# A change to a kernel

A Trainium2 kernel in raw Bass for eight cores. Each change is traced through the code before it is run; then its result is given, and at the end why.

## The inputs

From the reference program:

~~~python
kernel_name = 'mk_sandwich_d1_jaxref_1024_4cd6b0'
def setup_inputs(seed: int = 0):
    np.random.seed(seed)
    _w = jnp.asarray
    def _L0_attn_setup():
        import jax, jax.numpy as jnp
        import numpy as np
        B, N, QD = (4, 4096, 1024)
        HEADS, DIM_HEAD = (8, 64)
        HID = HEADS * DIM_HEAD
        SCALE = DIM_HEAD ** (-0.5)
        key = jax.random.key(seed)
        ks = jax.random.split(key, 6)
        s_in = 1.0 / np.sqrt(QD)
        s_h = 1.0 / np.sqrt(HID)
        return {'x': jax.random.normal(ks[0], (B, N, QD), dtype=jnp.float32), 'Wq': jax.random.uniform(ks[1], (QD, HID), jnp.float32, -s_in, s_in), 'Wk': jax.random.uniform(ks[2], (QD, HID), jnp.float32, -s_in, s_in), 'Wv': jax.random.uniform(ks[3], (QD, HID), jnp.float32, -s_in, s_in), 'Wo': jax.random.uniform(ks[4], (HID, QD), jnp.float32, -s_h, s_h), 'bo': jax.random.uniform(ks[5], (QD,), jnp.float32, -s_h, s_h)}
    _L0_attn_in = _L0_attn_setup()
    def _L0_ffn_setup():
        import jax, jax.numpy as jnp
        import numpy as np
        TOP_K = 2
        key = jax.random.key(seed)
        ks = jax.random.split(key, 8)
        B, S, D = (2, 2048, 1024)
        N_r, N_s = (16, 2)
        u = jax.random.normal(ks[0], (B, S, D), dtype=jnp.float32)
        centroids = jax.random.normal(ks[1], (N_r, D), dtype=jnp.float32)
        expert_biases = jnp.zeros((N_r,), dtype=jnp.float32)
        Wr = jax.random.normal(ks[2], (N_r, D, D), dtype=jnp.float32) * (1.0 / np.sqrt(D))
        br = jax.random.normal(ks[3], (N_r, D), dtype=jnp.float32) * 0.01
        Ws = jax.random.normal(ks[4], (N_s, D, D), dtype=jnp.float32) * (1.0 / np.sqrt(D))
        bs = jax.random.normal(ks[5], (N_s, D), dtype=jnp.float32) * 0.01
        return {'u': u, 'centroids': centroids, 'expert_biases': expert_biases, 'Wr': Wr, 'br': br, 'Ws': Ws, 'bs': bs}
    _L0_ffn_in = _L0_ffn_setup()
    _d = {
        "L0_attn_x": _L0_attn_in["x"],
        "L0_attn_Wq": _L0_attn_in["Wq"],
        "L0_attn_Wk": _L0_attn_in["Wk"],
        "L0_attn_Wv": _L0_attn_in["Wv"],
        "L0_attn_Wo": _L0_attn_in["Wo"],
        "L0_attn_bo": _L0_attn_in["bo"],
        "L0_ffn_centroids": _L0_ffn_in["centroids"],
        "L0_ffn_expert_biases": _L0_ffn_in["expert_biases"],
        "L0_ffn_Wr": _L0_ffn_in["Wr"],
        "L0_ffn_br": _L0_ffn_in["br"],
        "L0_ffn_Ws": _L0_ffn_in["Ws"],
        "L0_ffn_bs": _L0_ffn_in["bs"],
    }
    _x0 = _d["L0_attn_x"]
    _d["L0_attn_x"] = jax.random.normal(jax.random.fold_in(jax.random.key(seed), 1), (8, 4096, 1024), dtype=_x0.dtype)
    del _x0
    return _d
~~~

## The kernel

This version passes the check below. Parts that the changes do not touch are left out, as marked.

~~~python
from contextlib import contextmanager
import numpy as np
import ml_dtypes
import concourse.bass as bass
import concourse.mybir as mybir
from concourse.bass_utils import run_bass_kernel_spmd
F32 = mybir.dt.float32
BF16 = mybir.dt.bfloat16
U32 = mybir.dt.uint32
I32 = mybir.dt.int32
AF = mybir.ActivationFunctionType
ALU = mybir.AluOpType
AX = mybir.AxisListType
N_CORES = 8
NTOK = 4096
D = 1024
P = 128
NT = NTOK // P
# ... lines 19 to 23 left out
NE = 16
NSH = 2
EPS = 1e-5
CAP = NTOK // P
SURE = 2 * NTOK // P
NSLOT = 2 * NTOK // P + NE - 1
# ... lines 30 to 35 stand in the diff
WSZ = 8 * D
HALF = WSZ // 2
class Queues:
    def __init__(self):
        self.lists = {k: [] for k in "PVAGS"}
        self.count = {}
        self.token = {}
        self.sem = {}
        self.seen = {}
        self.now = None
    def own(self, eng, fn):
        self.lists[eng].append((fn, None, 0))
    def put(self, eng, key, fn, chan=None, n=1):
        chan, step = (chan, 16 * n) if chan else (eng, 1)
        self.count[chan] = self.count.get(chan, 0) + step
        assert key not in self.token, key
        self.token[key] = (chan, self.count[chan])
        self.lists[eng].append((fn, chan, step))
    def wait(self, e, *key):
        chan, value = self.token[key]
        mark = (self.now, chan)
        if self.seen.get(mark, 0) < value:
            self.seen[mark] = value
            e.wait_ge(self.sem[chan], value)
    def emit(self, eng, e):
        self.now = eng
        for fn, chan, step in self.lists[eng]:
# ... lines 63 to 65 left out
            if chan != eng:
                for one in done:
                    one.then_inc(self.sem[chan], 16)
            else:
                if done is not None:
                    done.then_inc(self.sem[chan], 1)
@contextmanager
def from_table(nc, e, prefix, tab, row, cols):
    first = nc.next_id()
    regs = [e.alloc_register(f"row{row}_{c}_{first}") for c, _ in cols]
    for reg, (c, _) in zip(regs, cols):
        e.reg_load(reg, tab[row:row + 1, c:c + 1])
    yield [(reg, e.snap(reg, donate=True).with_bounds(min_val=0, max_val=m)) for reg, (_, m) in zip(regs, cols)]
    for reg in regs:
        e.free_register(reg)
    for n in range(first, nc.next_id()):
        try:
            tmp = nc.lookup_reg(f"{prefix}_tmp_{n}")
        except ValueError:
            continue
        e.free_register(bass.RegisterHandle(name=tmp.name, engine=tmp.engine))
def build_nc():
    nc = bass.Bass("TRN2", target_bir_lowering=False)
    def ext(name, shape, dt=F32):
        return nc.dram_tensor(name, shape, dt, kind="ExternalInput").ap()
# ... lines 91 to 98 left out
    wr = ext("wr", [NE, P, WSZ])
    ws = ext("ws", [NSH, P, WSZ])
# ... lines 101 to 107 stand in the diff
    wbf = internal("wbf", [NE + 1, P, WSZ], BF16)
    xd = internal("xd", [NE * NTOK, D], BF16)
    yr = internal("yr", [NSLOT * P, D], F32)
    gtd = internal("gtd", [NE + NSH, NTOK], BF16)
    size = 212736
    base, _ = nc.bump_sbuf(size, "left", align_bytes=128)
    AT = nc.alloc_sbuf_tensor_at
    def at(name, shape, dt, off):
        return AT(name, shape, dt, offset=base + off)
    XH = 0
    WB = 131072
# ... lines 119 to 122 left out
    def const(name, shape, dt):
        n = int(np.prod(shape[1:])) * (2 if dt == BF16 else 4)
        t = at(name, shape, dt, cur[0])
        cur[0] += (n + 31) // 32 * 32
        return t
    sq = const("sq", [P, 4 * P], BF16)
    eye = sq[:, 0:P]
    upper = sq[:, P:2 * P]
    ones = sq[:, 2 * P:3 * P]
# ... lines 132 to 144 stand in the diff
    gate = const("gate", [P, 2 * NT], F32)
    cA = const("cA", [P, NT], F32)
    nm2 = const("nm2", [P, NT], F32)
# ... lines 148 to 155 stand in the diff
    rs = [const(f"rs{i}", [P, 4], F32) for i in range(2)]
# ... lines 157 to 168 left out
    s4 = const("s4", [P, 64], F32)
    mx = const("mx", [P, 32], F32)
# ... lines 171 to 183 left out
    TM = (cur[0] + 127) // 128 * 128
# ... lines 185 to 211 left out
    ub = [at(f"ub{i}", [P, D], BF16, (WB + 16384 if i < 8 else TM + 4096 - 16384) + i * 2048) for i in range(NU)]
    uT = [at(f"uT{i}", [P, D], BF16, TM + i * 2048) for i in range(2)]
# ... lines 214 to 227 stand in the diff
    brx = at("brx", [NE + NSH, D], BF16, RO)
    assert TM + 17408 <= size, (TM, size)
# ... lines 230 to 237 left out
    Q = Queues()
    put, wait = Q.put, Q.wait
# ... lines 240 to 255 left out
    def setup():
# ... lines 257 to 265 left out
        put("G", ("wk",), lambda e: (wait(e, "X", 0), [e.dma_start(out=wkb[:], in_=wk[:])])[-1], "d_wk")
        put("G", ("wv",), lambda e: (wait(e, "X", 3), [e.dma_start(out=wvb[:], in_=wv[:])])[-1], "d_wv")
        put("G", ("wq",), lambda e: (wait(e, "wk"), [e.dma_start(out=wqb[:], in_=wq[:])])[-1], "d_wq")
# ... lines 269 to 279 left out
    def X(t):
        def f(e):
            if t >= RES + 4:
                wait(e, "H", t - 4)
            if t >= 8:
                wait(e, "X", t - 8)
# ... lines 286 to 289 left out
    def ST(t):
        g, i = divmod(t, 4)
        def f(e):
            wait(e, "X", t)
# ... lines 294 to 315 left out
        def f(e):
            wait(e, "RS", g)
            if t >= 2:
                wait(e, "TH", t - 2)
            return e.tensor_scalar(hb[t % 2][:], xt(t)[:], ag[g % 2][:, 2 * i:2 * i + 1],
                                   rs[g % 2][:, i:i + 1], ALU.subtract, ALU.mult)
        put("V", ("H", t), f)
    def TH(t):
        key = ("TH", t)
# ... lines 325 to 337 left out
        def f(e):
            wait(e, "TH", t)
            if g >= 2:
                wait(e, "Q", 4 * (g - 2) + 3)
            o = hT[g % 2][:].rearrange("p (k n) -> p k n", k=8)[:, :, i * P:(i + 1) * P]
            return e.copy(o, pT[rT.bank(("TH", t))][:].rearrange("p (k n) -> p k n", k=8))
        put("A", ("EH", t), f)
    def K(g, c):
        key = ("K", g, c)
# ... lines 347 to 391 left out
        def f(e):
            wait(e, "TK", g, 3)
            if g >= 1:
                wait(e, "E", g - 1)
            return e.copy(ek[h][:], pK[h])
# ... lines 397 to 399 left out
        key = ("V", t)
# ... lines 401 to 412 left out
        def f(e):
            wait(e, "V", t)
            if t >= 4:
                wait(e, "E", t // 4 - 1)
            return e.copy(vb[t % 4][:], pm[rM.bank(("V", t))])
        put("A", ("EV", t), f)
    def E(g):
        key = ("E", g)
# ... lines 421 to 435 left out
        def f(e):
            wait(e, "DK", g)
            wait(e, "EU", g - 1)
            return e.activation(alk[:], dmk[:], AF.Exp)
# ... lines 440 to 465 left out
        key = ("Q", t)
# ... lines 467 to 491 left out
        def f(e):
            wait(e, "QS", t)
            if t >= 2:
                wait(e, "QN", t - 2)
            return e.activation(qe[t % 2][:], qs[t % 2][:], AF.Exp)
        put("A", ("QE", t), f)
    def QR(t):
        def f(e):
            wait(e, "QE", t)
            if t >= 2:
                wait(e, "QN", t - 2)
            e.tensor_reduce(qsm[t % 2][:].rearrange("p (h o) -> p h o", o=1), heads(qe[t % 2][:]), AX.X, ALU.add)
            e.drain()
            return e.reciprocal(rq[t % 2][:], qsm[t % 2][:])
        put("V", ("QR", t), f)
    def QN(t):
        def f(e):
            wait(e, "QR", t)
            if t >= 2:
                wait(e, "TQ", t - 2)
            return e.tensor_tensor(heads(qn[t % 2][:]), heads(qe[t % 2][:]), over(rq[t % 2][:]), ALU.mult)
        put("G", ("QN", t), f)
    def TQ(t):
        key = ("TQ", t)
        rT.take(key, ("EQ", t))
        def f(e):
            wait(e, "QN", t)
            rT.free(e, key)
            for c in range(4):
                m = e.transpose(pT[rT.bank(key)][:, c * P:(c + 1) * P], qn[t % 2][:, c * P:(c + 1) * P], eye)
            return m
        put("P", key, f)
    def EQ(t):
        def f(e):
            wait(e, "TQ", t)
            return e.copy(qT[t][:], pT[rT.bank(("TQ", t))][:, 0:512])
# ... lines 528 to 551 left out
        def f(e):
            if q >= 4:
                wait(e, "PS", q - 4)
            return [e.dma_start(out=stg[q % 4][:], in_=wr[n][:, c])]
# ... lines 556 to 558 left out
        def f(e):
            wait(e, "PL", q)
            return [e.dma_start(out=wbf[n][:, c], in_=stg[q % 4][:])]
# ... lines 562 to 565 left out
    def first_pass():
# ... lines 567 to 573 left out
        for g in range(NG):
# ... lines 575 to 629 left out
            V(t[1])
# ... lines 631 to 647 stand in the diff
            EV(t[2])
            EK(g, 0)
            EK(g, 1)
# ... lines 651 to 672 stand in the diff
            QS(t[1])
            QR(t[0])
# ... lines 675 to 685 stand in the diff
                TC()
# ... lines 687 to 714 left out
    def TC():
        key = ("TC",)
        rT.take(key, ("EC",))
        def tc(e):
            wait(e, "EU", NG - 1)
# ... lines 720 to 724 left out
        put("V", ("EC",), lambda e: (wait(e, "TC"), e.tensor_copy(ctxT[:], pT[rT.bank(key)][:, 0:512]))[-1])
# ... lines 726 to 767 left out
    def X2(t):
        def f(e):
            wait(e, "Q", NT - 1)
# ... lines 771 to 806 left out
        def f(e):
            wait(e, "S1", t)
            if t >= 2:
                wait(e, "Y", t - 2)
            e.activation(lv[t % 2][:, 0:1], ag[t % 2][:, 1:2], AF.Ln, bias=epsc[:])
            e.drain()
            return e.activation(rs[t % 2][:, 0:1], lv[t % 2][:, 0:1], AF.Exp, scale=-0.5)
# ... lines 814 to 844 left out
        def f(e):
            wait(e, "SQ", t)
            if t % 2:
                return e.tensor_scalar(un(t)[:], xh[t][:], nm2[:, t:t + 1], rs2[:, t:t + 1], ALU.add, ALU.mult)
            e.drain()
            return e.activation(un(t)[:], xh[t][:], AF.Identity, bias=nr2[:, t:t + 1], scale=rs2[:, t:t + 1])
        put("V" if t % 2 else "A", ("U", t), f)
    def TU(t):
        key = ("TU", t)
        rT.take(key, ("EU2", t))
        def f(e):
            wait(e, "U", t)
            rT.free(e, key)
            for k in range(8):
                m = e.transpose(pT[rT.bank(key)][:, k * P:(k + 1) * P], un(t)[:, k * P:(k + 1) * P], eye)
            return m
        put("P", key, f)
    def EU2(t):
        def f(e):
            wait(e, "TU", t)
            if t >= 2:
                wait(e, "SC", t - 2)
            return e.copy(uT[t % 2][:], pT[rT.bank(("TU", t))][:])
# ... lines 868 to 919 left out
        def f(e):
            wait(e, "RA", b)
            if b >= 1:
                wait(e, "RW", b - 1)
            n = 17 * BATCHES[b][1]
            return e.activation(e4[:, 0:n], d4[:, 0:n], AF.Exp)
# ... lines 926 to 928 left out
        before = BATCHES[b - 1][1] if b else 4
# ... lines 930 to 976 left out
        def f(e):
            wait(e, "RB", b)
            if b >= 1:
                wait(e, "RC", b - 1)
            e.matmul(counts(b), upper, M4[:, 0:n], start=True, stop=False)
            return e.matmul(counts(b), ones, Mc[:, 0:n], start=False, stop=True)
        put("P", ("RK", b), f)
    def TG(b):
        key = ("TG", b)
        rT.take(key, ("EG", b))
        def f(e):
            wait(e, "RW", b)
            rT.free(e, key)
            for i in range(BATCHES[b][1]):
                m = e.transpose(pT[rT.bank(key)][0:NE, i * P:(i + 1) * P], Gb[:, i * 16:(i + 1) * 16], eye)
            return m
# ... lines 993 to 995 left out
        def f(e):
            wait(e, "TG", b)
            if b >= 1:
                wait(e, "GD", b - 1)
            return e.copy(gts[:, 0:w * P], pT[rT.bank(("TG", b))][0:NE, 0:w * P])
# ... lines 1001 to 1022 left out
    def SCAT(b, part=None):
        t0, w = BATCHES[b]
        def f(e):
# ... lines 1026 to 1031 left out
            else:
                wait(e, "S1", min(NT - 1, t0 + w + 5 + part))
# ... lines 1034 to 1043 left out
    def second_pass():
        plan = {}
        for b, (t0, w) in enumerate(BATCHES):
            done = t0 + w + 3
            late = b >= NB - 3
            steps = (0, 1, 1, 2) if b == NB - 3 else (0, 0, 0, 1) if late else (0, 1, 2, 3)
# ... lines 1050 to 1055 stand in the diff
                for i in range(w):
                    plan.setdefault(done + 2 + i, []).append((SCAT, b, i))
        for s in range(NT + 4):
# ... lines 1059 to 1089 left out
            q, odd = divmod(s, 2)
            if 24 + q < 4 * len(PRE):
                if odd:
                    PS(24 + q)
                else:
# ... lines 1095 to 1106 stand in the diff
            wait(e, "RC", NB - 2)
            w = BATCHES[-1][1]
            return e.matmul(n16p, ones, Mc[:, 16 * w:16 * (w + 1)], start=True, stop=True)
# ... lines 1110 to 1123 stand in the diff
            wait(e, "RX", NB - 1)
            dr = e.drain
# ... lines 1126 to 1134 left out
            dr()
            e.scalar_tensor_tensor(B, T, float(P), A, ALU.mult, ALU.is_le)
# ... lines 1137 to 1210 stand in the diff
            if n == 0:
                wait(e, "GD", NB - 1)
                wait(e, "TG", NB - 1)
                e.tensor_copy(yf[:], pos[:])
                e.drain()
            for c in range(4 * n, 4 * n + 4):
                e.tensor_scalar(rt1[:], eall[:], float(c), off[:, c:c + 1], ALU.is_equal, ALU.mult)
                e.drain()
                m = e.tensor_tensor(yf[:], yf[:], rt1[:], ALU.add)
                e.drain()
# ... lines 1221 to 1249 stand in the diff
        with e.Else():
            with e.If_eq(buf, 1):
# ... lines 1252 to 1267 stand in the diff
                for q in range(4 * len(PRE) - 4, 4 * len(PRE)):
# ... lines 1269 to 1278 stand in the diff
        with e.If_ne(buf, 3):
            dma().then_inc(sem, 16)
        with e.Else():
            e.nop().then_inc(sem, 16)
# ... lines 1283 to 1294 stand in the diff
            with from_table(nc, e, "SP", tabi, j, cols) as regs:
                def dma():
                    rows = xb[bass.ds(regs[0][1], 1), :, :].rearrange("a p d -> (a p) d")
                    return e.dma_start(out=xs[j % 4][:], in_=rows)
                if j < SURE:
                    dma().then_inc(Q.sem[f"d_xl{j % 4}"], 16)
                else:
                    unless_last(e, regs[1][0], Q.sem[f"d_xl{j % 4}"], dma)
# ... lines 1303 to 1305 left out
        key = ("TX2", j)
        rT.take(key, ("EX", j))
        def f(e):
            wait(e, "XL", j)
            rT.free(e, key)
            for k in range(8):
                m = e.transpose(pT[rT.bank(key)][:, k * P:(k + 1) * P], xs[j % 4][:, k * P:(k + 1) * P], eye)
            return m
        put("P", key, f)
# ... lines 1315 to 1321 stand in the diff
            if j >= SURE:
                wait(e, "EX", j - 2)
            b = pT[rT.bank(("TX2", j))]
            if j % 2:
# ... lines 1326 to 1345 stand in the diff
                    m = e.matmul(pa[j % 2][:, o * 512:(o + 1) * 512], xsT[j % 2][:, k * P:(k + 1) * P],
                                 wfull[:, c:c + 512], start=(k == 0), stop=(k == 7))
                m.then_inc(Q.sem["P"], 1)
# ... lines 1349 to 1355 stand in the diff
                    with e.If_eq(buf, 1):
                        both(e, 1, first)
# ... lines 1358 to 1362 left out
    def EO(j, o):
# ... lines 1364 to 1372 stand in the diff
                wait(e, "EO", j - 3, o)
            s = slice(o * 512, (o + 1) * 512)
            if o == 0:
# ... lines 1376 to 1399 stand in the diff
    def PASS(j):
        def f(e):
            if not passed:
                seen = dict(Q.seen)
            else:
                seen = passed[0][2]
            reg = e.alloc_register(f"pass{j}")
            e.reg_load(reg, tabi[j:j + 1, 0:1])
            for o in range(2):
                wait(e, "EO", j - 2, o)
# ... lines 1410 to 1413 left out
    def PASSED():
        def f(e):
            total = Q.token[("MM2", NSLOT - 1)][1]
            while passed:
                j, branch, seen, reg = passed.pop()
                branch.__exit__(None, None, None)
                with e.Else():
                    e.matmul(pa[j % 2][:, 0:P], eye, eye, start=True, stop=True).then_inc(
                        Q.sem["P"], total - skipped_from[j])
                e.free_register(reg)
            Q.seen.clear()
            Q.seen.update(seen)
# ... lines 1426 to 1437 stand in the diff
        EX(0)
        for j in range(NSLOT):
            if j >= SURE:
                skipped_from[j] = Q.count["P"]
# ... lines 1442 to 1451 stand in the diff
            if j == 1:
# ... lines 1453 to 1456 left out
                YP(j - 5)
# ... lines 1458 to 1467 stand in the diff
            wait(e, "YP", 3)
# ... lines 1469 to 1471 left out
    def slots_done(e):
        wait(e, "MM2", NSLOT - 1)
    def GT(c):
        def f(e):
            if c == 0:
                wait(e, "GD", NB - 1)
# ... lines 1478 to 1483 left out
    def UR(t):
        def f(e):
            if t >= 4:
                wait(e, "SH", t - 4)
# ... lines 1488 to 1493 stand in the diff
                wait(e, "NR")
# ... lines 1495 to 1497 left out
    def TS(t):
        key = ("TS", t)
        rT.take(key, ("ES", t))
        def f(e):
            wait(e, "UR", t)
            rT.free(e, key)
            for k in range(8):
                m = e.transpose(pT[rT.bank(key)][:, k * P:(k + 1) * P], ub2[t % 4][:, k * P:(k + 1) * P], eye)
            return m
        put("P", key, f)
    def ES(t):
        def f(e):
            wait(e, "TS", t)
            if t == 0:
                slots_done(e)
            if t >= 2:
                wait(e, "SH", t - 2)
            return e.activation(uT2[t % 2][:], pT[rT.bank(("TS", t))][:], AF.Copy, scale=0.5)
        put("A", ("ES", t), f)
    def SH(t):
# ... lines 1518 to 1524 stand in the diff
                wait(e, "EO", NSLOT - 1, 1)
# ... lines 1526 to 1529 left out
            for o in range(2):
                b = pa[t % 2][:, o * 512:(o + 1) * 512]
                e.matmul(b, gtx[t // 8 % 2][:, t % 8 * P:(t % 8 + 1) * P], brx[:, o * 512:(o + 1) * 512],
                         start=True, stop=False)
# ... lines 1534 to 1540 stand in the diff
    def RG(t, k):
# ... lines 1542 to 1596 left out
        def f(e):
            wait(e, "BF", t)
            if t >= 2:
                wait(e, "OUT", t - 2)
            return e.activation(zo[t % 2][:], xh[t][:], AF.Identity, bias=fb[t % 2][:, 0:1])
# ... lines 1602 to 1612 left out
    def last_pass():
# ... lines 1614 to 1627 left out
        for s in range(NT + 2):
# ... lines 1629 to 1635 left out
            if s in (9, 17):
# ... lines 1637 to 1648 stand in the diff
        def end(e):
# ... lines 1650 to 1656 left out
        def f(e):
            wait(e, "set")
            return e.memset(hv[:], 0.5)
# ... lines 1660 to 1667 left out
    tables()
# ... lines 1669 to 1675 stand in the diff
    with nc.Block() as block:
        @block.sync
        def _(e):
            Q.emit("S", e)
        @block.gpsimd
        def _(e):
# ... lines 1682 to 1686 left out
        def _(e):
            Q.emit("P", e)
        @block.vector
        def _(e):
            Q.emit("V", e)
        @block.scalar
        def _(e):
# ... lines 1694 to 1707 stand in the diff
    return cst, sq.astype(ml_dtypes.bfloat16)
def kernel(L0_attn_x, L0_attn_Wq, L0_attn_Wk, L0_attn_Wv, L0_attn_Wo,
# ... lines 1710 to 1720 left out
    cst, sq = constants()
# ... lines 1722 to 1740 left out
~~~

## The check

Each version is built for the chip and then run in the instruction-level simulator with its race detector on. The run must end, and the outputs must be finite and agree with the reference within bounds. A version can fail by a data race, a semaphore race, a deadlock, NaN or inf, wrong values, a read of memory that it has not written, or a refusal by the build. The simulator fills memory that was never written with NaN and refuses most reads of bytes that still belong to an earlier tile. The race detector takes semaphore waits and drains, with what follows from them, as order. Queue order serves between TensorE's matmuls and transposes, except in the row-tile case below; on another engine it does not order a compute instruction's write after an earlier compute instruction's read, whatever the distance. It also counts as data races, when nothing orders them, two engines on one PSUM bank and 32-partition quadrant, reads included; two matmuls from different row tiles of one tiling mode into one bank and quadrant; and two Pool instructions in which different Q7 cores both read or both write the same 16 partitions, the cores being counted from each operand's start partition. A wait on an engine's compute instruction covers its earlier compute instructions. Most reads of SBUF or PSUM bytes last written under another tensor's name are refused, padding included.

## Change 1, to the kernel above

~~~diff
--- before.py
+++ after.py
@@ -30,6 +30,8 @@
 NU = 13
 RES = 13
 PRE = (1, 2, 4, 6, 8, 10, 12, 14)
+VISIT = 4
+NEAR = 8
 BATCHES = [(4 * b, 4) for b in range(7)] + [(28, 2), (30, 2)]
 NB = len(BATCHES)
 QTR = 2 * D
@@ -101,7 +103,7 @@
     brr = ext("brr", [NE, D])
     bss = ext("bss", [NSH, D])
     sq_in = ext("sq_in", [P, 4 * P], BF16)
-    cst_in = ext("cst_in", [P, 80])
+    cst_in = ext("cst_in", [P, 96])
     out = nc.dram_tensor("out", [NTOK, D], F32, kind="ExternalOutput").ap()
     def internal(name, shape, dt):
         return nc.dram_tensor(name, shape, dt, kind="Internal").ap()
@@ -132,13 +134,13 @@
     rows3 = sq[:, 3 * P:4 * P]
     ct = const("ct", [P, 8 * NE], BF16)
     ebr = const("ebr", [P, NE], F32)
-    cst = const("cst", [P, 80], F32)
+    cst = const("cst", [P, 96], F32)
     iota16 = cst[:, 0:16]
     ebase = cst[:, 16:32]
     thr32 = cst[:, 32:64]
-    thr5 = cst[:, 64:69]
-    pcol = cst[:, 69:70]
-    prep = cst[:, 71:80]
+    odd = cst[:, 64:80]
+    pcol = cst[:, 80:81]
+    prep = cst[:, 81:90]
     ones16 = const("ones16", [P, 16], F32)
     epsc = const("epsc", [P, 1], F32)
     pos = const("pos", [P, 2 * NT], U32)
@@ -148,8 +150,8 @@
     rs2 = const("rs2", [P, NT], F32)
     nr2 = const("nr2", [P, NT], F32)
     eall = const("eall", [P, 2 * NT], F32)
-    zidx = const("zidx", [P, NE], U32)
-    tabi = const("tabi", [P, 6], I32)
+    zidx = const("zidx", [P, NE + 1], U32)
+    tabi = const("tabi", [P, 8], I32)
     bn = [const(f"bn{i}", [P, 12], F32) for i in range(2)]
     ag = [const(f"ag{i}", [P, 8], F32) for i in range(2)]
     lv = [const(f"lv{i}", [P, 4], F32) for i in range(2)]
@@ -214,14 +216,14 @@
     gts = at("gts", [NE, 512], BF16, TM + 16384)
     ypos = at("ypos", [P, 2 * NT], U32, TM + 16384)
     yf = at("yf", [P, 2 * NT], F32, TM + 16640)
-    zero = at("zero", [P, D], BF16, WB + 32768)
+    zero = at("zero", [P, D], BF16, TM + 14336)
     wfull = at("wfull", [P, 3 * WSZ], BF16, WB)
     xs = [at(f"xs{i}", [P, D], BF16, V8 + i * 2048) for i in range(4)]
     xsT = [at(f"xsT{i}", [P, D], BF16, TM + i * 2048) for i in range(2)]
     ro = [at(f"ro{i}", [P, D], F32, TM + 4096 + i * 4096) for i in range(3)]
-    rr = [at(f"rr{i}", [P, D], F32, WB + (i * 4096 if i < 4 else 32768)) for i in range(5)]
-    zo = [at(f"zo{i}", [P, D], F32, WB + 36864 + i * 4096) for i in range(2)]
-    uT2 = [at(f"uT2_{i}", [P, D], BF16, WB + 45056 + i * 2048) for i in range(2)]
+    rr = [at(f"rr{i}", [P, D], F32, WB + i * 4096) for i in range(5)]
+    zo = [at(f"zo{i}", [P, D], F32, WB + 20480 + i * 4096) for i in range(2)]
+    uT2 = [at(f"uT2_{i}", [P, D], BF16, WB + 28672 + i * 2048) for i in range(2)]
     gtx = [at(f"gtx{i}", [NE + NSH, NTOK // 4], BF16, V8 + i * 2048) for i in range(2)]
     acc = [at(f"acc{i}", [P, D], F32, TM + i * 4096) for i in range(3)]
     ub2 = [at(f"ub2_{i}", [P, D], BF16, (V8 + 4096 if i < 2 else TM + 8192) + i * 2048) for i in range(4)]
@@ -631,17 +633,14 @@
             TK(g, 2)
             if n:
                 H(n[1])
-                TH(n[0])
             X4(g, 1)
-            if n:
-                EH(n[0])
             EV(t[1])
             V(t[2])
             TK(g, 3)
             if n:
-                TH(n[1])
+                TH(n[0])
                 H(n[2])
-                EH(n[1])
+                EH(n[0])
             X4(g, 2)
             if g == NG - 1:
                 WO()
@@ -651,22 +650,24 @@
             PL(3 * g + 2)
             V(t[3])
             if n:
-                TH(n[2])
+                TH(n[1])
                 H(n[3])
-                EH(n[2])
+                EH(n[1])
             X4(g, 3)
             EV(t[3])
             PS(3 * g + 1)
             QQ(t[0])
             if n:
-                TH(n[3])
-                EH(n[3])
+                TH(n[2])
+                EH(n[2])
             else:
                 E(g)
             QS(t[0])
             QE(t[0])
             QQ(t[1])
             if n:
+                TH(n[3])
+                EH(n[3])
                 E(g)
             else:
                 EU(g)
@@ -675,11 +676,11 @@
             QN(t[0])
             QE(t[1])
             QQ(t[2])
-            if n:
-                EU(g)
             QS(t[2])
             QR(t[1])
             QN(t[1])
+            if n:
+                EU(g)
             if not n:
                 TQ(t[0])
                 EQ(t[0])
@@ -1050,6 +1051,9 @@
             for one, i in zip((RA, RB, RC, RW), steps):
                 if one is not RW or b < NB - 1:
                     plan.setdefault(done + i, []).append((one, b))
+            if b == NB - 1:
+                plan[done].append((ZZ,))
+                plan[done].append((LD0, 2))
             if late:
                 plan[done + steps[2]].append((SCAT, b))
             else:
@@ -1095,12 +1099,13 @@
                     PL(24 + q)
             if s == 20:
                 LD0(0)
-                ZZ()
+            if s == NT - 1:
+                LD0(1)
     def ZZ():
         def zz(e):
-            wait(e, "W", 17)
+            wait(e, "W", NT - 1)
             return e.memset(zero[:], 0.0)
-        put("V", ("ZZ",), zz)
+        put("G", ("ZZ",), zz)
     def tables():
         def cn(e):
             wait(e, "RB", NB - 1)
@@ -1110,14 +1115,15 @@
         put("P", ("CN",), cn)
         n16 = s4[:, 0:16]
         T = s4[:, 16:32]
-        S = s4[:, 32:48]
         A = s4[:, 48:64]
         B = d4[:, 0:16]
         off = d4[:, 16:32]
         tmp = d4[:, 32:48]
-        sc = [mx[:, i:i + 1] for i in range(24)]
-        big = xsT[0][:].bitcast(F32)
-        tf = at("tf", [P, 8], F32, TM + 15488)
+        sc = [mx[:, i:i + 1] for i in range(32)]
+        big = xsT[1][:].bitcast(F32)
+        wk16 = [big[:, 16 * i:16 * i + 16] for i in range(20)]
+        hc = big[:, 320:337]
+        tf = big[:, 352:360]
         def zx(e):
             wait(e, "CN")
             wait(e, "SC", NT - 1)
@@ -1137,74 +1143,118 @@
             dr()
             e.scalar_tensor_tensor(tmp, B, float(2 * NE * NTOK), tmp, ALU.mult, ALU.add)
             dr()
-            return e.tensor_copy(zidx[:], tmp)
+            return e.tensor_copy(zidx[:, 0:1], tmp[:, 0:1])
         put("V", ("ZX",), zx)
-        def tb(e):
+        one, oth, Tx, key, TI = wk16[0:5]
+        def total(e, out, a, b, col):
+            e.scalar_tensor_tensor(out, a, 1.0, b, ALU.mult, ALU.mult, accum_out=col)
+        def zy(e):
             wait(e, "ZX")
             dr = e.drain
-            e.tensor_tensor_scan(S, ones16[:], T, 0.0, ALU.mult, ALU.add)
-            dr()
-            e.tensor_scalar(sc[21], S[:, 15:16], -1.0, pcol, ALU.add, ALU.min)
-            e.tensor_scalar(sc[22], S[:, 15:16], -1.0, pcol, ALU.add, ALU.is_ge)
-            dr()
-            e.tensor_tensor(S, S, T, ALU.subtract)
-            e.tensor_scalar(sc[18], sc[22], -3.0, 3.0, ALU.mult, ALU.add)
-            e.tensor_scalar(sc[23], sc[21], -1.0, None, ALU.add)
-            dr()
-            e.tensor_scalar(A, S, sc[21], None, ALU.is_le)
-            e.tensor_scalar(B, S, sc[23], None, ALU.is_le)
-            e.tensor_scalar(tmp, iota16, -float(NTOK), None, ALU.mult)
-            dr()
-            e.reduce_sum(sc[0], A, axis=AX.X)
-            e.reduce_sum(sc[1], B, axis=AX.X)
-            e.scalar_tensor_tensor(off, S, float(P), tmp, ALU.mult, ALU.add)
-            dr()
-            e.tensor_tensor(tmp, A, S, ALU.mult)
-            dr()
-            e.reduce_max(sc[2], tmp, axis=AX.X)
-            e.tensor_scalar(sc[3], sc[0], -1.0, None, ALU.add)
-            e.tensor_tensor(sc[5], sc[0], sc[1], ALU.subtract)
-            dr()
-            e.tensor_tensor(sc[4], sc[21], sc[2], ALU.subtract)
-            e.tensor_tensor(sc[6], sc[5], sc[22], ALU.mult)
-            e.tensor_scalar(sc[7], sc[0], 15.0, None, ALU.is_le)
-            e.tensor_scalar(sc[16], sc[0], 1.0, 16.0, ALU.add, ALU.min)
-            dr()
-            e.tensor_scalar(tf[:, 5:6], sc[3], float(CAP), sc[4], ALU.mult, ALU.add)
-            e.tensor_tensor(sc[14], sc[6], sc[7], ALU.mult)
-            e.tensor_tensor(tf[:, 1:2], sc[6], sc[0], ALU.mult)
-            e.tensor_scalar(A[:, 0:5], thr5, sc[3], None, ALU.is_le)
-            e.tensor_scalar(B[:, 0:5], thr5, sc[16], None, ALU.is_le)
-            dr()
-            e.reduce_sum(sc[10], A[:, 0:5], axis=AX.X)
-            e.reduce_sum(sc[11], B[:, 0:5], axis=AX.X)
-            e.tensor_tensor(sc[19], sc[14], sc[16], ALU.mult)
-            dr()
-            e.tensor_scalar(sc[12], sc[10], -3.0, sc[3], ALU.mult, ALU.add)
-            e.tensor_scalar(tf[:, 3:4], sc[11], -3.0, sc[16], ALU.mult, ALU.add)
-            e.tensor_scalar(A[:, 0:9], prep, sc[19], None, ALU.is_equal)
-            dr()
-            e.reduce_sum(sc[20], A[:, 0:9], axis=AX.X)
-            dr()
-            e.tensor_scalar(tf[:, 0:1], sc[12], sc[18], 3.0, ALU.add, ALU.min)
-            e.tensor_tensor(tf[:, 4:5], sc[20], sc[19], ALU.mult)
-            dr()
-            e.tensor_tensor(tf[:, 2:3], sc[19], tf[:, 4:5], ALU.subtract)
-            dr()
-            return e.tensor_copy(tabi[:], tf[:, 0:6])
+            e.tensor_tensor_scan(TI, ones16[:], T, 0.0, ALU.mult, ALU.add)
+            e.scalar_tensor_tensor(key, T, 16.0, iota16, ALU.mult, ALU.add)
+            e.tensor_scalar(wk16[5], iota16, -float(NTOK), None, ALU.mult)
+            dr()
+            e.reduce_max(sc[0], key[:, 3:16], axis=AX.X)
+            e.tensor_tensor(Tx, TI, T, ALU.subtract)
+            dr()
+            e.tensor_scalar(one, key, sc[0], None, ALU.is_equal)
+            e.scalar_tensor_tensor(off, Tx, float(P), wk16[5], ALU.mult, ALU.add)
+            dr()
+            total(e, wk16[6], one, tmp, sc[1])
+            e.scalar_tensor_tensor(wk16[7], one, float(2 * NE * NTOK), tmp, ALU.mult, ALU.add)
+            total(e, wk16[8], one, iota16, sc[2])
+            total(e, wk16[9], one, T, sc[3])
+            total(e, wk16[10], one, Tx, sc[4])
+            e.tensor_scalar(oth, one, -1.0, 1.0, ALU.mult, ALU.add)
+            dr()
+            e.tensor_copy(zidx[:, 1:16], wk16[7][:, 1:16])
+            return e.tensor_copy(zidx[:, 16:17], sc[1])
+        put("V", ("ZY",), zy)
+        def tb(e):
+            wait(e, "ZY")
+            dr = e.drain
+            big_id, big_n, big_tx, total_n = sc[2], sc[3], sc[4], TI[:, 15:16]
+            own, g, pi, E, Sx, gt, v1, w, w1, tgt, buf, G, F, J, I = wk16[5:20]
+            jm, dummy = sc[5], sc[6]
+            e.memset(hc[:, 0:3], 0.0)
+            e.tensor_tensor(own, T, oth, ALU.mult)
+            e.tensor_scalar(g, T, -1.0, float(VISIT), ALU.mult, ALU.add)
+            e.tensor_scalar(gt, iota16, big_id, None, ALU.is_gt)
+            e.scalar_tensor_tensor(w1, iota16, big_id, iota16, ALU.is_gt, ALU.subtract)
+            e.tensor_scalar(jm, total_n, -1.0, pcol, ALU.add, ALU.min)
+            e.tensor_scalar(dummy, total_n, pcol, None, ALU.is_le)
+            dr()
+            e.tensor_tensor_scan(pi, ones16[:], own, 0.0, ALU.mult, ALU.add)
+            e.scalar_tensor_tensor(g, g, 0.0, oth, ALU.max, ALU.mult)
+            e.tensor_scalar(w, w1, -1.0, 2.0, ALU.mult, ALU.add)
+            e.tensor_scalar(v1, w1, -1.0, 1.0, ALU.mult, ALU.add)
+            e.tensor_tensor(buf, odd, gt, ALU.is_equal)
+            dr()
+            e.tensor_tensor_scan(hc[:, 3:17], ones16[:, 0:14], g[:, 2:16], 0.0, ALU.mult, ALU.add)
+            e.scalar_tensor_tensor(w1, w, big_id, w, ALU.is_ge, ALU.add)
+            e.tensor_scalar(buf, buf, -1.0, 2.0, ALU.mult, ALU.add)
+            dr()
+            e.tensor_scalar(hc[:, 3:17], hc[:, 3:17], big_n, None, ALU.min)
+            e.scalar_tensor_tensor(tgt, w, 15.5, w1, ALU.is_lt, ALU.mult)
+            e.tensor_tensor(buf, buf, oth, ALU.mult)
+            dr()
+            e.tensor_tensor(E, pi, hc[:, 0:16], ALU.add)
+            e.tensor_copy(tgt[:, 0:1], big_id)
+            e.memset(buf[:, 0:1], 0.0)
+            dr()
+            e.tensor_tensor(Sx, E, own, ALU.subtract)
+            e.tensor_scalar(F, E, jm, None, ALU.is_le)
+            e.scalar_tensor_tensor(J, E, pcol, oth, ALU.is_equal, ALU.mult)
+            dr()
+            e.scalar_tensor_tensor(I, Sx, jm, F, ALU.is_le, ALU.subtract)
+            total(e, gt, F, own, sc[7])
+            total(e, w, J, tgt, sc[8])
+            total(e, g, J, buf, tf[:, 3:4])
+            dr()
+            e.reduce_sum(sc[9], I, axis=AX.X)
+            total(e, w1, I, iota16, sc[10])
+            total(e, pi, I, Sx, sc[11])
+            total(e, G, I, Tx, sc[12])
+            total(e, F, I, buf, sc[13])
+            total(e, J, I, v1, sc[14])
+            e.tensor_scalar(g[:, 0:9], prep, sc[8], None, ALU.is_equal)
+            dr()
+            last = sc[15]
+            e.tensor_scalar(last, sc[9], -1.0, 1.0, ALU.mult, ALU.add)
+            e.tensor_tensor(sc[16], jm, sc[11], ALU.subtract)
+            e.reduce_sum(sc[17], g[:, 0:9], axis=AX.X)
+            e.tensor_tensor(sc[18], pcol, dummy, ALU.mult)
+            e.tensor_scalar(sc[19], dummy, 3.0, None, ALU.mult)
+            dr()
+            e.tensor_tensor(sc[20], last, sc[7], ALU.mult)
+            e.scalar_tensor_tensor(sc[21], last, big_id, sc[10], ALU.mult, ALU.add)
+            e.scalar_tensor_tensor(sc[22], last, big_tx, sc[12], ALU.mult, ALU.add)
+            e.scalar_tensor_tensor(sc[23], last, float(NE), sc[14], ALU.mult, ALU.add)
+            e.tensor_copy(tf[:, 4:5], sc[17])
+            e.tensor_copy(tf[:, 2:3], sc[8])
+            e.tensor_tensor(tf[:, 0:1], sc[13], sc[19], ALU.max)
+            dr()
+            e.tensor_tensor(sc[24], sc[16], sc[20], ALU.subtract)
+            dr()
+            e.scalar_tensor_tensor(tf[:, 1:2], sc[24], 0.0, sc[23], ALU.is_equal, ALU.mult)
+            e.scalar_tensor_tensor(tf[:, 5:6], sc[21], float(CAP), sc[24], ALU.mult, ALU.add)
+            e.scalar_tensor_tensor(tf[:, 6:7], sc[22], sc[24], sc[18], ALU.add, ALU.max)
+            dr()
+            return e.tensor_copy(tabi[:, 0:7], tf[:, 0:7])
         put("V", ("TB",), tb)
     def ZF(n):
         def f(e):
             wait(e, "ZX")
             wait(e, "ZZ")
-            if n == 1:
+            if n:
                 wait(e, "TB")
-            if n >= 8:
+            if 8 <= n < NE:
                 wait(e, "ZF", n - 8)
             return [e.indirect_dma_start(
                 out=xd[:], out_offset=bass.IndirectOffsetOnAxis(ap=zidx[:, n:n + 1], axis=0),
                 in_=zero[:], in_offset=None, bounds_check=last_row[0], oob_is_err=False)]
-        put("G", ("ZF", n), f, f"d_zf{n % 8}")
+        put("G", ("ZF", n), f, f"d_zf{n % 8 if n < NE else 8}")
     def YP(n):
         off = d4[:, 16:32]
         def f(e):
@@ -1221,29 +1271,25 @@
             return m if n < 3 else e.tensor_copy(ypos[:], yf[:])
         put("V", ("YP", n), f)
     def LD0(n):
+        b = (0, 2, 1)[n]
         def f(e):
             if n == 0:
                 wait(e, "W", 15)
             if n == 1:
+                wait(e, "W", NT - 1)
+            if n == 2:
                 wait(e, "SCAT", batch_of[NT - 6])
                 wait(e, "TU", NT - 6)
-            if n == 2:
-                wait(e, "W", NT - 1)
-                for k in range(NE - 8, NE):
-                    wait(e, "ZF", k)
             if n:
                 for q in range(4 * n - 4, 4 * n):
                     wait(e, "PS", q)
-            return [e.dma_start(out=wfull[:, n * WSZ + h * QTR:n * WSZ + (h + 1) * QTR],
+            return [e.dma_start(out=wfull[:, b * WSZ + h * QTR:b * WSZ + (h + 1) * QTR],
                                 in_=(wbf if n else wr)[n][:, h * QTR:(h + 1) * QTR]) for h in range(4)]
-        put("G", ("LD0", n), f, f"d_v{n}" if n else "d_w0", 4)
-    def loads_until(n):
-        kind = [m for m in range(NE + 1) if (m in PRE or m == NE) == (n in PRE or n == NE)]
-        return sum(m <= n and m % 3 == n % 3 for m in kind)
-    def fetch(e, b, src, chan, part):
+        put("G", ("LD0", n), f, f"d_w{b}", 4)
+    def fetch(e, b, src, part):
         for h in part:
             e.dma_start(out=wfull[:, b * WSZ + h * QTR:b * WSZ + (h + 1) * QTR],
-                        in_=src[:, h * QTR:(h + 1) * QTR]).then_inc(Q.sem[f"{chan}{b}"], 16)
+                        in_=src[:, h * QTR:(h + 1) * QTR]).then_inc(Q.sem[f"d_w{b}"], 16)
     def by_buffer(e, buf, one):
         with e.If_eq(buf, 0):
             one(0)
@@ -1252,16 +1298,7 @@
                 one(1)
             with e.Else():
                 one(2)
-    def WL(j, h):
-        def f(e):
-            wait(e, "TB")
-            wait(e, "MM2", j - 1)
-            with from_table(nc, e, "Pool", tabi, j, ((2, NE - 1), (3, 2))) as ((reg, val), (buf, _)):
-                with e.If_ne(reg, 0):
-                    src = wr[bass.ds(val, 1), :, :].rearrange("a p c -> (a p) c")
-                    by_buffer(e, buf, lambda b: fetch(e, b, src, "d_w", (2 * h, 2 * h + 1)))
-        Q.own("G", f)
-    def WH(j):
+    def WL(j):
         def f(e):
             if j == 1:
                 wait(e, "TB")
@@ -1269,10 +1306,17 @@
                     wait(e, "PS", q)
                 wait(e, "WSO", NG - 1)
             wait(e, "MM2", j - 1)
-            with from_table(nc, e, "Pool", tabi, j, ((4, NE), (3, 2))) as ((reg, val), (buf, _)):
-                with e.If_ne(reg, 0):
-                    src = wbf[bass.ds(val, 1), :, :].rearrange("a p c -> (a p) c")
-                    by_buffer(e, buf, lambda b: fetch(e, b, src, "d_v", range(4)))
+            def load(src, most):
+                with from_table(nc, e, "Pool", tabi, j, ((2, most), (3, 2))) as ((_, val), (buf, _)):
+                    weights = src[bass.ds(val, 1), :, :].rearrange("a p c -> (a p) c")
+                    by_buffer(e, buf, lambda b: fetch(e, b, weights, range(4)))
+            with from_table(nc, e, "Pool", tabi, j, ((2, NE),)) as ((some, _),):
+                with e.If_ne(some, 0):
+                    with from_table(nc, e, "Pool", tabi, j, ((4, 1),)) as ((prepared, _),):
+                        with e.If_eq(prepared, 0):
+                            load(wr, NE - 1)
+                        with e.Else():
+                            load(wbf, NE)
         Q.own("G", f)
     xb = xd.rearrange("(b p) d -> b p d", p=P)
     def unless_last(e, buf, sem, dma):
@@ -1283,12 +1327,15 @@
     def XL(j):
         def f(e):
             if j == 0:
-                wait(e, "TB")
                 wait(e, "W", NT - 1)
                 wait(e, "SCAT", NB - 2)
                 wait(e, "SCAT", NB - 1)
+                wait(e, "ZF", 0)
+                return [e.dma_start(out=xs[0][:], in_=xd[0:P, :])]
+            wait(e, "TB")
+            wait(e, "ZF", NE)
             if j < NE:
-                wait(e, "ZF", j)
+                wait(e, "ZF", min(j + 1, NE - 1))
             if j >= 4:
                 wait(e, "TX2", j - 4)
             cols = ((5, NE * CAP - 1), (0, 3)) if j >= SURE else ((5, NE * CAP - 1),)
@@ -1315,7 +1362,9 @@
     def EX(j):
         def f(e):
             wait(e, "TX2", j)
-            if j < 2:
+            if j == 0:
+                wait(e, "SC", NT - 1)
+            if j == 1:
                 wait(e, "TB")
             if j >= 2:
                 wait(e, "MM2", j - 2)
@@ -1326,20 +1375,33 @@
                 return e.tensor_copy(xsT[1][:], b[:])
             return e.copy(xsT[0][:], b[:])
         put("V" if j % 2 else "A", ("EX", j), f)
+    def arrival(e, j, b, first):
+        loads = ([(NE, 2)], [(v + 1, v // 2) for v in range(2, 15, 2)],
+                 [(v + 1, v // 2 + 1) for v in range(1, 14, 2)])[b]
+        for code, m in loads:
+            if code == NE or code <= j + 1:
+                with e.If_eq(first, code):
+                    e.wait_ge(Q.sem[f"d_w{b}"], 64 * m)
+    def RD(j):
+        def f(e):
+            with from_table(nc, e, "Activation", tabi, j, ((1, NE),)) as ((first, _),):
+                with e.If_ne(first, 0):
+                    with from_table(nc, e, "Activation", tabi, j, ((0, 2),)) as ((buf, _),):
+                        by_buffer(e, buf, lambda b: arrival(e, j, b, first))
+            e.sem_inc(Q.sem["rd"], 16)
+            return []
+        put("A", ("RD", j), f, "rd")
     def MM2(j):
         def f(e, o):
             wait(e, "EX", j)
             if j == 0:
-                wait(e, "TB")
                 wait(e, "Y", NT - 1)
             if j >= 2:
                 wait(e, "EO", j - 2, o)
-            return None
         def both(e, b, first):
-            with e.If_ne(first, 0):
-                for n in range(b, min(NE, j + 1), 3):
-                    with e.If_eq(first, n + 1):
-                        e.wait_ge(Q.sem[f"d_v{b}" if n in PRE else f"d_w{b}"], 64 * loads_until(n))
+            if 0 < j < NEAR:
+                with e.If_ne(first, 0):
+                    arrival(e, j, b, first)
             for o in range(2):
                 for k in range(8):
                     c = b * WSZ + k * D + o * 512
@@ -1349,7 +1411,18 @@
         def f0(e):
             f(e, 0)
             f(e, 1)
-            with from_table(nc, e, "PE", tabi, j, ((0, 3), (1, NE))) as ((buf, _), (first, _)):
+            if j == 0:
+                wait(e, "LD0", 0)
+                both(e, 0, None)
+                return
+            if j == 1:
+                wait(e, "TB")
+            if j >= NEAR:
+                wait(e, "RD", j)
+            cols = ((0, 3), (1, NE)) if j < NEAR else ((0, 3),)
+            with from_table(nc, e, "PE", tabi, j, cols) as regs:
+                buf = regs[0][0]
+                first = regs[-1][0]
                 with e.If_eq(buf, 0):
                     both(e, 0, first)
                 with e.Else():
@@ -1364,9 +1437,11 @@
         def f(e):
             wait(e, "MM1" if o == 0 else "MM2", j)
             if j < 3:
-                wait(e, "TB")
                 wait(e, "SCAT", NB - 2)
                 wait(e, "SCAT", NB - 1)
+                if j == 2:
+                    for n in range(8, NE + 1):
+                        wait(e, "ZF", n)
             else:
                 wait(e, "YS", j - 3)
             if j >= SURE:
@@ -1376,24 +1451,31 @@
                 return e.copy(ro[j % 3][:, s], pa[j % 2][:, s])
             return e.tensor_copy(ro[j % 3][:, s], pa[j % 2][:, s])
         put("A" if o == 0 else "V", ("EO", j, o), f)
+    yb = yr.rearrange("(b p) d -> b p d", p=P)
     def ys(j):
         return f"d_ys{j % 3}" if j < SURE else f"d_ye{j}"
     def YS(j):
         def f(e):
-            def rows():
-                wait(e, "EO", j, 0)
-                wait(e, "EO", j, 1)
-                return e.dma_start(out=yr[j * P:(j + 1) * P, :], in_=ro[j % 3][:])
-            if j < SURE:
-                return [rows()]
-            seen = dict(Q.seen)
-            with from_table(nc, e, "SP", tabi, j, ((0, 3),)) as ((buf, _),):
-                with e.If_ne(buf, 3):
+            if j == 0:
+                wait(e, "EO", 0, 0)
+                wait(e, "EO", 0, 1)
+                return [e.dma_start(out=yr[0:P, :], in_=ro[0][:])]
+            cols = ((6, NSLOT - 1), (0, 3)) if j >= SURE else ((6, NSLOT - 1),)
+            with from_table(nc, e, "SP", tabi, j, cols) as regs:
+                def rows():
+                    wait(e, "EO", j, 0)
+                    wait(e, "EO", j, 1)
+                    return e.dma_start(out=yb[bass.ds(regs[0][1], 1), :, :].rearrange("a p d -> (a p) d"),
+                                       in_=ro[j % 3][:])
+                if j < SURE:
+                    return [rows()]
+                seen = dict(Q.seen)
+                with e.If_ne(regs[1][0], 3):
                     rows().then_inc(Q.sem[ys(j)], 16)
                 with e.Else():
                     e.dma_start(out=yr[j * P:(j + 1) * P, :], in_=xh[j - SURE][:]).then_inc(Q.sem[ys(j)], 16)
-            Q.seen.clear()
-            Q.seen.update(seen)
+                Q.seen.clear()
+                Q.seen.update(seen)
             return []
         put("S", ("YS", j), f, ys(j))
     passed = []
@@ -1426,12 +1508,10 @@
         Q.own("P", f)
     skipped_from = {}
     def experts():
-        for n in range(4):
+        ZF(0)
+        ZF(NE)
+        for n in range(1, 8):
             ZF(n)
-        LD0(1)
-        for n in range(4, NE):
-            ZF(n)
-        LD0(2)
         for j in range(4):
             XL(j)
         TX2(0)
@@ -1442,10 +1522,15 @@
                 PASS(j)
             if j + 4 < NSLOT:
                 XL(j + 4)
+            if j == 0:
+                MM2(0)
             if j + 1 < NSLOT:
                 TX2(j + 1)
                 EX(j + 1)
-            MM2(j)
+            if j:
+                MM2(j)
+            if NEAR <= j + 1 < NSLOT:
+                RD(j + 1)
             EO(j, 0)
             EO(j, 1)
             YS(j)
@@ -1458,10 +1543,10 @@
             if j == 9:
                 BR()
             if j + 1 < NSLOT:
-                WL(j + 1, 0)
-                WH(j + 1)
-            if j >= 1:
-                WL(j, 1)
+                WL(j + 1)
+            if j == 0:
+                for n in range(8, NE):
+                    ZF(n)
         PASSED()
     def BR():
         def brx_f(e):
@@ -1488,6 +1573,8 @@
             elif t >= 2:
                 for j in range(NSLOT - 3, NSLOT):
                     wait(e, "YS", j)
+                    wait(e, "EO", j, 0)
+                    wait(e, "EO", j, 1)
             else:
                 slots_done(e)
             if t % 2 == 0:
@@ -1518,7 +1605,7 @@
         def f(e):
             wait(e, "ES", t)
             if t == 0:
-                e.wait_ge(Q.sem["d_v1"], 64 * loads_until(NE))
+                e.wait_ge(Q.sem["d_w2"], 64 * 8)
                 wait(e, "BRX")
                 wait(e, "BSX")
                 wait(e, "EO", NSLOT - 1, 0)
@@ -1534,7 +1621,7 @@
                 e.matmul(b, eye, ub2[t % 4][:, o * 512:(o + 1) * 512], start=False, stop=False)
                 for k in range(8):
                     m = e.matmul(b, uT2[t % 2][:, k * P:(k + 1) * P],
-                                 wfull[:, WSZ + k * D + o * 512:WSZ + k * D + (o + 1) * 512],
+                                 wfull[:, 2 * WSZ + k * D + o * 512:2 * WSZ + k * D + (o + 1) * 512],
                                  start=False, stop=(k == 7))
             return m
         put("P", ("SH", t), f)
@@ -1637,12 +1724,12 @@
                 GT(s // 8 + 1)
             if 0 <= s - 2 < NT:
                 Z(s - 2)
+            if s + 3 < NT:
+                UR(s + 3)
             if s < NT:
                 CC(s)
             if 0 <= s - 2 < NT:
                 O(s - 2)
-            if s + 3 < NT:
-                UR(s + 3)
             if 0 <= s - 1 < NT:
                 RF(s - 1)
                 BF(s - 1)
@@ -1669,7 +1756,6 @@
     experts()
     last_pass()
     for b in range(3):
-        Q.count.setdefault(f"d_v{b}", 0)
         Q.count.setdefault(f"d_w{b}", 0)
     for name in Q.count:
         Q.sem[name] = nc.alloc_semaphore("s_" + name)
@@ -1694,14 +1780,14 @@
             Q.emit("A", e)
     return nc
 def constants():
-    cst = np.zeros((P, 80), np.float32)
+    cst = np.zeros((P, 96), np.float32)
     cst[:, 0:16] = np.arange(16)
     cst[:, 16:32] = np.arange(16) * CAP * P
     cst[:, 32:64] = np.arange(32) * P
     cst[:, 32] = -1.0
-    cst[:, 64:69] = (np.arange(5) + 1) * 3
-    cst[:, 69] = np.arange(P)
-    cst[:, 71:80] = [*PRE, NE]
+    cst[:, 64:80] = np.arange(16) % 2
+    cst[:, 80] = np.arange(P)
+    cst[:, 81:90] = [*PRE, NE]
     three = np.zeros((P, P))
     three[[0, 32, 64]] = 1.0
     sq = np.concatenate([np.eye(P), np.triu(np.ones((P, P)), 1), np.ones((P, P)), three], axis=1)
~~~

### Trace

1. Hunks in order.
- Constants `VISIT`, `NEAR`; `cst` 80→96 columns, new `odd`; `zidx` 17 columns, `tabi` 8.
- `zero` moves to TM+14336; `rr`, `zo`, `uT2` packed into WB..WB+32768.
- First pass: `TH`/`EH` one position later, `EU(g)` after `QN(t[1])`.
- Second pass: `ZZ`, `LD0(2)` planned at `done` of the last batch; `LD0(1)` at s=31; `ZZ` moves to Pool.
- `tables`: scratch moves to `xsT[1]`; new `ZY`; `TB` rewritten, with `accum_out`.
- `ZF`: n=16 added on `d_zf8`; every n>0 waits `TB`.
- `LD0`: buffers (0,2,1), all on `d_w{b}`; `d_v*` removed; `WL`/`WH` merged.
- `XL`, `EX`, `MM2`, `EO`, `YS`: slot 0 freed from `TB`; new `arrival`, `RD` on Activation, semaphore `rd`.
- `YS` writes `yb` at column 6; `experts` reordered; `UR` gains `EO` waits; `SH` reads buffer 2 and waits `d_w2` ≥ 512; `UR(s+3)` earlier.

2. Space. Constants grow 64+32+0 bytes (`zidx` 64→68, rounded to 96; `tabi` 24→32, both 32). TM moves by at most 128. TM is not printed, so the assert on `TM + 17408` cannot be summed.

3. `zero` placement. `ub[i]` for i≥8 sits at TM−12288+2048·i: `ub[8]` TM+4096, `ub[12]` TM+12288..14336. `zero` fills 14336..16384, between `ub[12]` and `gts`. The old `tf` at TM+15488 is gone. `ro[2]` spans TM+12288..16384 and covers `zero`. Do all fills finish before `EO(2)` writes it? `ZF(8..15)` each wait `ZF(n-8)`, and `EO(2,o)` waits `ZF` 8..16, which covers all 17. The names at TM+14336 during the second pass are left out; `ZZ` waits `W(NT-1)`.

4. Plan. Last batch: done = 30+2+3 = 35, inside `range(NT + 4)`. `steps` = (0,0,0,1); `plan[35]` exists from `RA`. `ZZ` and `LD0(2)` enter Pool at s=35. `LD0(2)` writes buffer 1, WB+16384..32768, over `ub[0..7]`; its waits `SCAT batch_of[26]`, `TU 26` are those of the old buffer-1 load. `un(t)`, which maps tiles to buffers, is left out. `LD0(1)` writes buffer 2 behind `W(31)`, which Pool waits for at s=31. The step that issues `W(31)`, and what it needs from Pool, is left out.

5. Scratch name. `big` is 512 fp32 of `xsT[1]`, aliasing `uT[1]`; `zx` waits `SC(NT-1)`. Slots: `wk16` 0..319, `hc` 320..336, `tf` 352..359. First reads: `wk16[5]` is written in ZY block 1 and read in block 3; `hc[0:3]` memset, `hc[3:17]` scanned, then `hc[0:16]` read after drains; `tf` columns 0–6 all written before the copy. `EX(1)` overwrites `xsT[1]` after `wait(e, "TB")`. `EX(0)` writes `xsT[0]` after `SC(NT-1)`, and no table scratch lives there now.

6. Vector hazards between drains. ZY block 4 reads `one`, `tmp`, `T`, `Tx`, writes distinct tiles and `sc[1..4]`. TB block 1 writes `own`=`wk16[5]`, `g`=`wk16[6]`, `gt`, `w1`, `hc`, `jm`, `dummy`; ZY's last two reads are `wk16[7]` and `sc[1]`, covered by `wait ZY`. Block 2: `pi`=`wk16[7]`, in-place `g`, `buf`. Block 3 reads `w` and writes `w1`, last read before the drain. Block 7 writes `gt`, `w`, `g`, `I`, reading `F`, `J`, `own`, `tgt`, `buf`. Block 8 writes `w1`, `pi`, `G`, `F`, `J`, `g[0:9]`, reading `I`, `Sx`, `Tx`, `buf`, `v1`, `sc[8]`: disjoint. Blocks 9–12 read only values from before a drain. Whether `accum_out` on `scalar_tensor_tensor` sums is not stated by the Trainium skill.

7. Table arithmetic. Take big=5, T=4 for all others. Visit number v = e−(e>big); `w1` = −v, `w` = v+2, `v1` = v+1. `buf`: v=1 (e=1, odd 1, gt 0) gives 2; v=2 gives 1; e=6, v=5 (odd 0, gt 1) gives 2. `tgt` maps visit v+2 back to an expert id; w=15 gives 16, the shared weights; w=16 gives 0. `tgt[0]`=big with `buf[0]`=0. `J` fires at p = E[e], the slot after visit e, loading into the buffer just released.

8. Load counts. `d_w0`: `LD0(0)` 64, big 128, so `(NE, 2)`. `d_w2`: visit 1 by `LD0(1)`, visits 3..13 six loads, shared as eighth: `v//2+1` and `64 * 8` agree. `d_w1`: visit 2 by `LD0(2)` is m=1, visit 14 is m=7. Codes: big 16, visits ≤15, distinct. Visit v starts at slot ≥ v given T≥1, so `code <= j + 1` holds. A load goes into a buffer only after `MM2(j-1)`, which follows the arrival wait of the earlier load, so each count has one meaning.

9. Big expert slots. `hc[:,e]` sums g over 2..e−1, capped at `big_n`; filler precedes visit 3 at the earliest. Buffer 0 reloads at p=E[0], issued behind `MM2(E[0]-1)`. Big slot index = jm − Σ own finished = `sc[24]`, 0 on first use, giving code 16. Output block `big_tx`+index matches `off` = Tx·128 − 4096e. Dummy slots take block p ≥ total, distinct from real blocks; buf = 3.

10. `RD`. `e.sem_inc(rd, 16)` matches the 16 counted by `put`; the empty list adds nothing. Activation order: EX(j+1) where j+1 is even, RD(j+1), EO(j,0). RD(j+1) waits a load from `WL(p)`, p ≤ j+1? Visit v+2 loads at the end of visit v and is used after visit v+1 (≥1 slot), so p ≤ j, needing `MM2(j-1)`. Big: p=E[0], first use after visits 1, 2. No cycle. `RD` has no `wait TB`, but Activation waited `MM1(j-1)`, and PE waited `TB` at j=1. Skipped dummies: first = 0, increments still fire; the shared load at p=total still issues since column 2 uses `pcol`.

11. Zero-fill against `XL`. Slot j reads the partial block of expert e. `XL(j)` covers fills ≤ j+1 plus big. Visit v has e ≤ v+1 ≤ j+1. Big's original index is disabled by +2·NE·NTOK, and column 16 carries it. `XL(0)` waits `ZF(0)` and both last scatters.

12. Pool order: ZF0, ZF16, ZF1–7, WL1, ZF8–15, WL2. WL1 waits `MM2(0)` ← XL0, EX0, LD0(0). SP, of the `XL` and `YS` steps: XL0–4, YS0, XL5, YS1, XL6 (ZF7), YS2 (EO2 needs ZF8–16, of which ZF8–15 are behind WL1), XL7 (ZF8). PE: TX2(0), MM2(0), TX2(1). The chain resolves.

13. Slot 0 without `TB`. `EO(0,o)` writes `ro[0]` over `ub[8..9]` after the last scatters; the scatters' relation to `TU` is left out. The locations of `d4`, `n16p` relative to `ro[0]` and `pa[0]` are also unprinted; `MM2(0)` follows `CN` on PE, and `XL(0)` waits `ZF(0)` ← `ZX`, so the `n16p` read precedes it.

14. Last pass. `rr`, `zo`, `uT2` lie in buffers 0–1; `ES(0)` waits `slots_done`; all loads there were awaited by arrivals before the last matmuls. First pass: `TH(n0)` precedes `H(n2)` in put order and the waits are by key; `rT` ring lines are left out.

15. Weighing. No fault follows from the printed lines. The riskiest new access is `EO(2)` overwriting `zero` under in-flight fills, closed by `for n in range(8, NE + 1): wait(e, "ZF", n)`. Residual risk lies in `accum_out`, `sem_inc` and the unprinted ring and aliases. The forecast is a pass.

Verdict before the run: it passes the check (chance of passing: 62 in 100).

### Result

The version passed the check.

## Why change 1 passed

A near version failed with a data race:

~~~text
RaceCondition: Single-core race (core 0)
WRITE(ub2_3_250) without proper synchronization with prior op WRITE(ro2_232) which is DVE instruction #1108, but this WRITE is only synchronized with DVE instructions through #1105.
Prior Instruction I-26672 : DVE TensorCopy out=[dt.float32@ro2_232_set+512:[[1024, 128], [1, 512]]] in=[dt.float32@pa1_set+512:[[1024, 128], [1, 512]]]  update:S[s_V]++1
[cut]
~~~

From that version to this one:

~~~diff
--- before.py
+++ after.py
@@ -1574,4 +1574,6 @@
                 for j in range(NSLOT - 3, NSLOT):
                     wait(e, "YS", j)
+                    wait(e, "EO", j, 0)
+                    wait(e, "EO", j, 1)
             else:
                 slots_done(e)
~~~

The tightest place is the reuse of `ro[2]` as `ub2[3]` in the last pass. `ro[2]` spans TM+12288..16384, `ub2[2]` sits at TM+12288..14336, and `ub2[3]` at TM+14336..16384, the half that `EO(j, 1)` writes on Vector (`ro2_232_set+512`, read from `pa1`, so an odd j). With NSLOT = 79 the waited slots are 76, 77, 78, and slot 77 uses `ro[2]` and `pa[1]`, so I-26672 is likely `EO(77, 1)`.

`wait(e, "YS", j)` alone does not cover it. For j ≥ SURE a dummy slot takes the `Else` branch of `YS`, which copies `xh[j - SURE]` and increments `d_ye{j}` without waiting on `EO`, while `EO` still runs. The check's rule decides: between compute instructions off TensorE, only waits and drains, with what follows from them, give order, so with `UR(3)` at its new place it needs an explicit drain or a wait that covers the Vector write. `wait(e, "EO", j, 1)` supplies it and prevents the reported pair; `wait(e, "EO", j, 0)` covers the Activation half under `ub2[2]`.

The earlier kernel had the same gap in `YS` and passed. It likely got the order through `CC(0)`, which was put ahead of `UR(3)` until this change moved `UR(s + 3)` up; `UR(3)` is put at s = 0, where `O(s - 2)` is not issued. The body of `CC` is not printed. On the chip: not run.

The trace in hindsight. No single step decided it: steps 6–13 went over the table, semaphore and deadlock risks, but the `ub2[3]`/`ro[2]` overlap was never examined. Step 1 only lists "`UR` gains `EO` waits"; step 14 skips `ub2` and the moved `UR(s + 3)`; step 15 ranks `EO(2)` over `zero` as riskiest, a real hazard that it closed correctly. Steps 10 and 11 contain false statements, and these do not bear on the race. Step 10 puts the shared load at p = total, but by step 7 it belongs to visit 13 and fires at that visit's end, before visit 14's slots, so below total when every T ≥ 1; its `first = 0` for dummies also holds only if the last real slot is not the first of its visit. Step 11 says `XL(j)` covers the fills up to j+1, but `XL(0)` waits for `ZF(0)` alone of the fills. Steps 2, 3, 4, 13 and 14 rested on left-out lines (TM, aliases at TM+14336, `un(t)`, `W`, the `rT` ring), and step 7's later arithmetic on an assumed summing `accum_out`. The pass settles these in the simulator for these inputs: space fits, `accum_out` and `sem_inc` build and behave, no deadlock.

To carry over. When a write into an aliased buffer is moved earlier and relies on a DMA's semaphore to cover the buffer's earlier writers, check every runtime branch of that DMA step: a branch that increments without waiting on those writers gives by itself no order after them, and the order must then come from another wait that covers them or from an explicit drain.
